# A change to a kernel

A Trainium2 kernel in raw Bass. Each change is traced through the code before it is run; then its result is given, and at the end why.

## The inputs

The reference program's inputs, by name, type and shape:

~~~text
L0_attn_x: float32 [2, 1024, 128]
L0_attn_Wq: float32 [128, 128]
L0_attn_Wk: float32 [128, 128]
L0_attn_Wv: float32 [128, 128]
L0_attn_Wf: float32 [128, 128]
L0_attn_bf: float32 [128]
L0_attn_Wg: float32 [128, 128]
L0_attn_Wout: float32 [128, 128]
L0_attn_gamma: float32 [128]
L0_attn_beta: float32 [128]
L0_ffn_W1: float32 [512, 128]
L0_ffn_b1: float32 [512]
L0_ffn_W2: float32 [128, 512]
L0_ffn_b2: float32 [128]
L1_attn_W_attn: float32 [128, 256]
L1_attn_b_attn: float32 [256]
L1_attn_W_k2: float32 [128, 128]
L1_attn_b_k2: float32 [128]
L1_attn_W_proj: float32 [128, 128]
L1_attn_b_proj: float32 [128]
L1_ffn_Wr: float32 [8, 128]
L1_ffn_br: float32 [8]
L1_ffn_W1: float32 [8, 512, 128]
L1_ffn_b1: float32 [8, 512]
L1_ffn_W2: float32 [8, 128, 512]
L1_ffn_b2: float32 [8, 128]
L2_attn_ln_gamma: float32 [128]
L2_attn_ln_beta: float32 [128]
L2_attn_Wq: float32 [128, 1024]
L2_attn_Wk: float32 [128, 1024]
L2_attn_Wv: float32 [128, 1024]
L2_attn_Wo: float32 [1024, 128]
L2_ffn_w_up: float32 [512, 128]
L2_ffn_w_down: float32 [128, 512]
L3_attn_lmlg: float32 [128]
L3_attn_theta: float32 [128]
L3_attn_last_conv_init: float32 [128]
L3_ffn_norm_g: float32 [128]
L3_ffn_norm_b: float32 [128]
L3_ffn_slot_g: float32 [128]
L3_ffn_slot_b: float32 [128]
L3_ffn_scale: float32 [1]
L3_ffn_slot_embeds: float32 [16, 64, 128]
L3_ffn_Wg: float32 [16, 128, 256]
L3_ffn_bg: float32 [16, 256]
L3_ffn_Wu: float32 [16, 128, 256]
L3_ffn_bu: float32 [16, 256]
L3_ffn_Wd: float32 [16, 256, 128]
L3_ffn_bd: float32 [16, 128]
~~~

## The kernel

This version passes the check below. Parts that the changes do not touch are left out, as marked.

~~~python
from contextlib import ExitStack
import numpy as np
import concourse.bass as bass
from concourse import mybir
F32 = mybir.dt.float32
F32R = mybir.dt.float32r
BF16 = mybir.dt.bfloat16
ALU = mybir.AluOpType
ACT = mybir.ActivationFunctionType
AX = mybir.AxisListType.X
P = 128
D = 128
BATCH, SEQ = 2, 1024
TOK = BATCH * SEQ
NT = TOK // P
TPB = SEQ // P
CH = 512
NCH = TOK // CH
TPC = CH // P
# ... lines 20 to 25 left out
class Stage:
    def __init__(self, nc, name):
        self.nc, self.name, self.stack, self.sems = nc, name, ExitStack(), []
# ... lines 29 to 35 left out
    def sb(self, name, shape, dt=F32):
        return self.stack.enter_context(self.nc.sbuf_tensor(f"{self.name}_{name}", shape, dt))
    def ps(self, name, shape, dt=F32):
        return self.stack.enter_context(self.nc.psum_tensor(f"{self.name}_{name}", shape, dt))
    def sem(self, name):
        self.sems.append(self.nc.alloc_semaphore(name=f"{self.name}_{name}"))
        return self.sems[-1]
class Chain:
    def __init__(self, eng, sem, first=0):
        self.eng, self.sem, self.first, self.n = eng, sem, first, 0
    def step(self, ins):
        ins.then_inc(self.sem, 1)
        self.n += 1
        self.eng.wait_ge(self.sem, self.first + self.n)
class Count:
    def __init__(self, i, times, plus):
        self.i, self.times, self.plus = i, times, plus
# ... lines 53 to 62 left out
def wait(eng, sem, value):
    if not (isinstance(value, int) and value <= 0):
        eng.wait_ge(sem, at_turn(value))
# ... lines 66 to 68 left out
def per_feature(row, tiles):
    return row.unsqueeze(1).to_broadcast([P, tiles, row.shape[1]])
def normalise(nc, C, name, src, dst, dstT=None, again=None, gamma=None, beta=None, columns=None, tiles=NT):
    HALF = tiles // 2
    with Stage(nc, name) as S:
# ... lines 74 to 81 left out
        own, normed, turned_ok, stored = S.sem("own"), S.sem("normed"), S.sem("turned_ok"), S.sem("stored")
        with nc.Block() as block:
# ... lines 84 to 130 left out
            if dstT is not None:
# ... lines 132 to 139 left out
                def _(act):
                    for g in range(tiles // TPC):
# ... lines 142 to 145 left out
                        else:
                            act.activation(dstT[:, at], turned[:, g, :], ACT.Identity, bias=columns[:, 1:2],
                                           scale=columns[:, 0:1]).then_inc(stored, 1)
def begin(nc, C, I, E, blank, weights, pairs, X):
    NW = 2 * len(weights)
    with Stage(nc, "begin") as S:
# ... lines 152 to 162 left out
        w_loaded, loaded, made = S.sem("w_loaded"), S.sem("loaded"), S.sem("made")
        cleared, numbered, tabled = S.sem("cleared"), S.sem("numbered"), S.sem("tabled")
        own, summed, totalled = S.sem("own"), S.sem("summed"), S.sem("totalled")
        below_ok, signed_ok, turned_ok = S.sem("below_ok"), S.sem("signed_ok"), S.sem("turned_ok")
        with nc.Block() as block:
# ... lines 168 to 215 left out
            def _(dve):
# ... lines 217 to 235 left out
                for w in range(NW):
                    dve.wait_ge(below_ok, w + 1)
                    dve.scalar_tensor_tensor(out=sign[:, w, :], in0=raw[:, w, :], scalar=cut[:, w:w + 1], in1=below[:, w, :],
                                             op0=ALU.is_gt, op1=ALU.subtract).then_inc(signed_ok, 1)
# ... lines 240 to 257 left out
def ffn(nc, C, name, X, xnT, up, down, b1, b2, fetch=None):
    with Stage(nc, name) as S:
# ... lines 260 to 271 left out
        with nc.Block() as block:
# ... lines 273 to 307 left out
            def _(act):
# ... lines 309 to 313 left out
                for c in range(NCH):
                    for m in range(MFF):
                        wait(act, up_ready, c * MFF + m + 1)
                        wait(act, low_done, (c - 1) * MFF + m + 1)
                        act.activation(whole[:, m, :], p_up[:, m, :], ACT.Gelu, bias=b1[:, m:m + 1]).then_inc(gelu_done, 1)
# ... lines 319 to 325 left out
            def _(dve):
# ... lines 327 to 332 left out
                def split(c):
                    at = slice(c * CH, (c + 1) * CH)
                    wait(dve, x_high, c + 1)
                    dve.tensor_tensor(xT[1][:, at], xnT[:, at], xT[0][:, at].bitcast(F32), ALU.subtract).then_inc(x_split, 1)
                split(0)
                split(1)
                for c in range(NCH):
                    for m in range(MFF):
                        wait(dve, high_done, c * MFF + m + 1)
                        dve.tensor_tensor(hidden[c % 2][1][:, m, :], whole[:, m, :], hidden[c % 2][0][:, m, :].bitcast(F32),
                                          ALU.subtract).then_inc(low_done, 1)
# ... lines 344 to 351 left out
def ffn_rms(nc, C, name, X, xnT, up, down, fetch=None):
    G = NT // TPC
    with Stage(nc, name) as S:
# ... lines 355 to 358 left out
        sums, root, scale = S.sb("sums", [P, NT]), S.sb("root", [P, NT]), S.sb("scale", [P, NT])
# ... lines 360 to 366 left out
        with nc.Block() as block:
# ... lines 368 to 423 left out
            def _(pool):
                chain = Chain(pool, own_pool)
                for g in range(G):
# ... lines 427 to 431 left out
                    pool.tensor_tensor(scale[:, at], root[:, at], C.neg_one[:, 0:TPC], ALU.pow).then_inc(scale_ready, 1)
            @block.vector
            def _(dve):
                def split(c):
                    at = slice(c * CH, (c + 1) * CH)
                    wait(dve, x_high, c + 1)
                    dve.tensor_tensor(xT[1][:, at], xnT[:, at], xT[0][:, at].bitcast(F32), ALU.subtract).then_inc(x_low, 1)
# ... lines 439 to 459 left out
H, HD = 16, 8
class ScanWeights:
    def __init__(self, S):
        self.W = {n: S.sb(n, [P, D]) for n in ("Wq", "Wk", "Wv", "Wf", "Wg", "Wout")}
        self.gamma, self.beta, self.bf = S.sb("gamma", [P, D]), S.sb("beta", [P, D]), S.sb("bf", [P, 1])
        self.loaded = S.sem("scan_loaded")
def fetch_scan(sp, I, G):
    for n in G.W:
        sp.dma_start(G.W[n][:, :], I[f"L0_attn_{n}"]).then_inc(G.loaded, 16)
    sp.dma_start(G.bf[:, :], I["L0_attn_bf"].unsqueeze(1)).then_inc(G.loaded, 16)
    sp.dma_start(G.gamma[:, :], I["L0_attn_gamma"].partition_broadcast(P)).then_inc(G.loaded, 16)
    sp.dma_start(G.beta[:, :], I["L0_attn_beta"].partition_broadcast(P)).then_inc(G.loaded, 16)
def gated_scan_mixer(nc, C, G, X, xn, xnT):
    with Stage(nc, "mix0") as M:
        mixed = M.sb("mixed", [P, NT, D])
        W, gamma, beta, bf, Wg, Wout = G.W, G.gamma, G.beta, G.bf, G.W["Wg"], G.W["Wout"]
        with Stage(nc, "scan") as S:
            krep_w = S.sb("krep_w", [P, HD, D])
            qrep_w = S.sb("qrep_w", [P, HD, D])
            with nc.Block() as block:
                @block.vector
                def _(dve):
                    dve.wait_ge(G.loaded, 16 * 9)
# ... lines 483 to 489 left out
def scan_over_tokens(nc, C, S, W, bf, krep_w, qrep_w, xnT, mixed):
# ... lines 491 to 506 left out
    with nc.Block() as block:
        @block.tensor
        def _(pe):
            with pe.Fori(0, BATCH) as b:
# ... lines 511 to 515 left out
                def k_of(j):
                    if j == 0:
                        pe.wait_ge(v_stored, b + 1)
                    else:
                        pe.wait_ge(vk_done, b * HD + j - 1)
                    product(p_k[j % 2], krep_w[:, j, :]).then_inc(k_ready, 1)
                def q_of(j):
                    if j == 0:
                        pe.wait_ge(g_stored, b + 1)
                    else:
                        pe.wait_ge(sq_done, b * HD + j)
                    product(p_q, qrep_w[:, j, :]).then_inc(q_ready, 1)
                pe.wait_ge(sq_done, b * HD)
# ... lines 529 to 532 left out
                for j in range(HD):
# ... lines 534 to 538 left out
                    pe.wait_ge(sq_done, b * HD + j + 1)
# ... lines 540 to 544 left out
        def _(act):
            with act.Fori(0, BATCH) as b:
                act.wait_ge(vk_done, b * HD)
# ... lines 548 to 550 left out
                act.activation(gT[:, :], p_q[:, :], ACT.Sigmoid, bias=bf[:, 0:1]).then_inc(g_stored, 1)
                act.wait_ge(summed, (b + 1) * HD)
# ... lines 553 to 555 left out
        def _(dve):
            with dve.Fori(0, BATCH) as b:
# ... lines 558 to 560 left out
                for j in range(HD):
                    dve.wait_ge(k_ready, b * HD + j + 1)
                    dve.tensor_tensor(vk[:, :], vT[:, :], p_k[j % 2][:, :], ALU.mult).then_inc(vk_done, 1)
                    dve.wait_ge(vk_done, b * HD + j + 1)
                    dve.tensor_tensor_scan(state[:, :], gT[:, :], vk[:, :], 0.0, ALU.mult, ALU.add).then_inc(own, 1)
                    dve.wait_ge(own, b * HD + j + 1)
                    dve.wait_ge(q_ready, b * HD + j + 1)
                    if j >= 2:
                        dve.wait_ge(summed, b * HD + j - 1)
                    else:
                        dve.wait_ge(summed, b * HD)
                    dve.tensor_tensor(sq[j % 2][:, :], state[:, :], p_q[:, :], ALU.mult).then_inc(sq_done, 1)
def gate_and_project(nc, C, X, xnT, mixed, Wg, Wout):
    G = NT // TPC
# ... lines 575 to 633 left out
class Experts:
    def __init__(self, nc, S):
        self.W1T = S.sb("W1T", [P, NEXP, DFF])
        self.W2T = S.sb("W2T", [P, NEXP, MFF, D])
        self.b1 = S.sb("b1", [P, NEXP * DFF])
        self.b2 = S.sb("b2", [P, NEXP * D])
        self.WrT = S.sb("WrT", [P, NEXP])
        self.br = S.sb("br", [P, NEXP])
        self.rank = S.sb("rank", [P, NEXP])
        self.before = S.sb("before", [P, P])
        self.same = S.sb("same", [P, NEXP, NT])
        self.multiples = S.sb("multiples", [P, NT])
        self.tiles = S.sb("tiles", [P, NSL])
        self.rows = {n: nc.dram_tensor(f"moe_{n}_rows", [NSL * P, ROW], F32, kind="Internal") for n in "ab"}
        self.results = nc.dram_tensor("moe_results", [TOK + NSL * P, D], F32, kind="Internal")
        self.fetched, self.blanked = S.sem("fetched"), S.sem("blanked")
def fetch_experts(sp, I, E, raw1, raw2):
    for e in range(0, NEXP, 2):
        two = slice(e, e + 2)
# ... lines 653 to 689 left out
def moe_ffn(nc, C, E, name, X, xn, xnT):
# ... lines 691 to 694 left out
    with Stage(nc, name) as S:
# ... lines 696 to 702 left out
        earlier = S.sb("earlier", [P, NEXP, NT])
# ... lines 704 to 735 left out
        with nc.Block() as block:
            @block.sync
            def _(sp):
# ... lines 739 to 745 left out
                for b in range(BATCH):
                    sp.dma_start(y[:, b * TPB:(b + 1) * TPB, :],
                                 results[b * SEQ:(b + 1) * SEQ, :].rearrange("(t p) d -> p t d", p=P)).then_inc(y_loaded, 16)
# ... lines 749 to 815 left out
            def _(act):
# ... lines 817 to 820 left out
                for g in range(NT // TPC):
                    t = slice(g * TPC, (g + 1) * TPC)
                    act.copy(sent_rows[:, t, 0:D], xn[:, t, :]).then_inc(copied, 1)
# ... lines 824 to 832 left out
            def _(dve):
# ... lines 834 to 846 left out
                dve.tensor_tensor(earlier[:, :, :], upto[:, :, :], pick[:, :, :], ALU.subtract).then_inc(summed, 1)
# ... lines 848 to 884 left out
                dve.wait_ge(y_loaded, 16 * BATCH)
                for b in range(BATCH):
                    t = slice(b * TPB, (b + 1) * TPB)
                    dve.scalar_tensor_tensor(out=X[:, t, :], in0=y[:, t, :], scalar=0.5, in1=X[:, t, :],
                                             op0=ALU.mult, op1=ALU.add)
UNITS = BATCH * H
NP = 3
VW = HD + 1
PAIRS = ((0, 0), (0, 1), (0, 2), (1, 0), (1, 1), (2, 0))
KR = len(PAIRS) * HD
NM = 2
KM = KR + NM
# ... lines 897 to 929 stand in the diff
            def _(sp):
                sp.dma_start(W[:, 0:2, :].rearrange("p a d -> p (a d)"), I["L1_attn_W_attn"]).then_inc(loaded, 16)
                sp.dma_start(W[:, 2, :], I["L1_attn_W_k2"]).then_inc(loaded, 16)
                sp.dma_start(bias[:, 0:2], I["L1_attn_b_attn"].rearrange("(a p) -> p a", p=P),
                             allow_slow_non_contiguous=True).then_inc(loaded, 16)
                sp.dma_start(bias[:, 2:3], I["L1_attn_b_k2"].unsqueeze(1)).then_inc(loaded, 16)
                sp.dma_start(out_bias[:, :], I["L1_attn_b_proj"].partition_broadcast(P)).then_inc(loaded, 16)
                sp.dma_start(shifted[0:112, :, :], xn[1:113, :, :]).then_inc(shifted_ok, 16)
                sp.dma_start(shifted[112:127, :, :], xn[113:128, :, :]).then_inc(shifted_ok, 16)
                sp.dma_start(shifted[127:128, 0:NT - 1, :], xn[0:1, 1:NT, :]).then_inc(shifted_ok, 16)
                sp.dma_start(shifted[127:128, NT - 1, :], xn[0:1, 0, :]).then_inc(shifted_ok, 16)
                for n, name in enumerate(("q", "k", "k2")):
                    sp.wait_ge(split, NCH * (n + 1))
# ... lines 943 to 950 stand in the diff
                pe.wait_ge(loaded, 80)
                for n in range(3):
                    for c in range(NCH):
                        i = n * NCH + c
                        if i >= 2:
                            pe.wait_ge(stored, i - 1)
                        pe.matmul(p[:, i % 2, :], W[:, n, :], xnT[:, c * CH:(c + 1) * CH],
                                  start=True, stop=True).then_inc(ready, 1)
            @block.scalar
            def _(act):
                act.wait_ge(biased, 1)
                for i in range(N):
                    n = i // NCH
# ... lines 964 to 971 stand in the diff
                chain = Chain(dve, own)
                dve.tensor_scalar(bias_s[:, 0:1], bias[:, 0:1], SCALE, None, ALU.mult)
                dve.tensor_copy(bias_s[:, 1:3], bias[:, 1:3]).then_inc(biased, 1)
                for i in range(N):
                    n, c = i // NCH, i % NCH
                    col = slice(c * CH, (c + 1) * CH)
# ... lines 978 to 992 stand in the diff
                for i in range(2):
                    rows = slice(i * 64, (i + 1) * 64)
                    for half in range(2):
                        pool.affine_select(out=halves[rows, half, :], in_=halves[rows, half, :], compare_op=ALU.not_equal,
                                           fill=1.0, base=64 * half, pattern=[[-1, P]], channel_multiplier=1)
                        for form in range(3):
                            pool.affine_select(out=masks[rows, form, half, :], in_=masks[rows, form, half, :],
                                               compare_op=ALU.is_ge, fill=-BIG, base=64 * half - min(form, 1),
                                               pattern=[[-1, P]], channel_multiplier=1).then_inc(masked, 1)
                pool.wait_ge(masked, 12)
                for i in range(2):
                    pool.memset(masks[i * 64:i * 64 + 1, 1, 0, 0:1], 0.0).then_inc(masked, 1)
                pool.wait_ge(masked, 14)
                pool.tensor_copy(ident16[:, :], C.ident[:, :])
                for n in range(2):
                    pool.memset(V[n][:, :, :, HD:VW], 1.0)
# ... lines 1009 to 1018 stand in the diff
def group_at(n):
    qc, kt = GROUPS[n]
    q0 = max(kt * P, qc * CH)
    return qc, kt, q0, (qc + 1) * CH - q0
def diagonals(quad, n):
    return quad * TPB + (n if n < TPC else n - TPC) + 1
# ... lines 1025 to 1032 stand in the diff
    timed += [(-LEAD + 0.3, "M", 0), (-LEAD + 5.2, "T", 0)]
    timed += [(QH * (n + 1) + 3.4, "V", n) for n in range(NG)]
    for qc, n in enumerate((TPC - 1, NG - 1)):
        timed += [(QH * (n + 1) + 4.9, "C", qc), (QH * (n + 1) + 9.1, "Y", qc)]
    SCHEDULE = [(what, n, -int(at // NE)) for at, what, n in sorted(timed, key=lambda x: x[0] % NE)]
# ... lines 1038 to 1045 stand in the diff
        max_parts = max_all[:, 0:NM * QH * TPB].rearrange("p (a i j t) -> p a i j t", a=NM, i=2, j=2)
        max_rows = S.sb("max_rows", [NM * QH * TPB, P], BF16)
        e = S.sb("e", [P, 3, QH, CH])
        y = S.sb("y", [P, 2, CH])
        recip = S.sb("recip", [P, 2, TPC, QH])
# ... lines 1051 to 1058 stand in the diff
        y_copied, recip_done, first_masked, errors_done = (S.sem("y_copied"), S.sem("recip_done"), S.sem("first_masked"),
                                                           S.sem("errors_done"))
# ... lines 1061 to 1080 stand in the diff
                        for i in range(2):
# ... lines 1082 to 1096 stand in the diff
                    strict = int(m >= QUADS)
                    kt, buf = GROUPS[n][1], (m * NG + n) % 3
                    wait(pool, e_done, m * NE + (n + 1) * QH)
                    ins = pool.affine_select(out=e[:, buf, :, 0:P], in_=e[:, buf, :, 0:P], compare_op=ALU.is_ge, fill=0.0,
                                             base=-strict, pattern=[[0, QH], [1, P]], channel_multiplier=-1)
                    if strict and kt == 0:
                        ins.then_inc(first_masked, 1)
                        wait(pool, first_masked, m - QUADS + 1)
                        ins = pool.memset(e[0:1, buf, :, 0:1], 1.0)
                    ins.then_inc(e_masked, 1)
                def errors(m):
                    b, h0 = m * QH // H, m * QH % H
                    tiles, cols = slice(b * TPB, (b + 1) * TPB), slice(h0 * HD, (h0 + QH) * HD)
                    wait(pool, slot_read, SLOT["Y", 1, m] + 1)
                    pool.tensor_tensor(V[1][:, m * QH:(m + 1) * QH, :, 0:HD],
# ... lines 1112 to 1122 stand in the diff
                    wait(pe, slot_read, SLOT[entry] - 1)
                    return p_s[SLOT[entry] % 2]
                def scores(m, s):
                    (g, c), pair = UNITS_S[s]
                    if s == 0:
                        wait(pe, loaded[m % SETS], (m // SETS + 1) * (4 * NP * 16))
                    slot = free_slot(("S", s, m))
                    n, w = m % SETS, min((g + 1) * P - c * CH, CH)
                    form = 0 if m < QUADS else 2 if g else 1
                    for j in (0, 1) if pair is None else (pair,):
                        at = j * w if pair is None else 0
                        for i in range(2):
                            rows = slice(i * 64, i * 64 + KR)
                            mm = pe.matmul(slot[:, i, at:at + w], q[rows, n, j, g * P:(g + 1) * P],
                                           k_[rows, n, j, c * CH:c * CH + w], start=True, stop=False, skip_group_check=True)
                        if (c == 1) == (g >= TPC):
                            for half in range(2):
                                for i in range(2):
                                    rows = slice(i * 64, i * 64 + 64)
# ... lines 1142 to 1145 left out
                def turn_max(m):
                    wait(pe, max_split, m + 1)
                    slot = free_slot(("T", 0, m))
                    pe.transpose(slot[:, 0, 0:P // 2].bitcast(BF16), max_all[:, :], ident16[:, :]).then_inc(slot_filled, 1)
                def exp_scores(m, i):
# ... lines 1151 to 1157 left out
                    pe.matmul(p_e[at % 3][:, 0:w], k_[rows, n, j // 2, kt * P:(kt + 1) * P], q[rows, n, j // 2, q0:q0 + w],
                              start=True, stop=True).then_inc(e_scores, 1)
                def times_values(m, n):
                    qc, kt, q0, w = group_at(n)
                    unit = m % QUADS * QH
                    if kt == 0:
                        wait(pe, y_copied, m * 2 + qc + 1)
                    if n == 0 and m >= QUADS:
                        wait(pe, errors_done, m - QUADS + 1)
                    wait(pe, e_done, m * NE + (n + 1) * QH)
                    if kt * P >= qc * CH:
                        wait(pe, e_masked, diagonals(m, n))
                    for j in range(QH):
                        mm = pe.matmul(p_y[32 * j:32 * j + VW, q0 - qc * CH:q0 - qc * CH + w],
                                       V[m // QUADS][:, unit + j, kt, :], e[:, (m * NG + n) % 3, j, 0:w],
                                       start=(kt == 0), stop=(kt == qc * TPC + TPC - 1), skip_group_check=True,
                                       tile_position=(0, 32 * j))
                    mm.then_inc(pv_done, 1)
                def turn_result(m, qc):
                    wait(pe, y_copied, m * 2 + qc + 2)
                    slot = free_slot(("Y", qc, m))
# ... lines 1179 to 1185 stand in the diff
                    elif what == "V":
                        times_values(m, n)
                    elif what == "S":
                        scores(m, n)
                    elif what == "T":
                        turn_max(m)
                    elif what == "Y":
                        turn_result(m, n)
            @block.scalar
            def _(act):
                def exponential(m, i):
                    n, j = i // QH, i % QH
                    qc, kt, q0, w = group_at(n)
                    at = m * NE + i
                    wait(act, e_scores, at + 1)
# ... lines 1201 to 1203 left out
                def copy_result(m, qc):
                    wait(act, pv_done, m * NG + (TPC, NG)[qc])
                    if m:
                        wait(act, slot_filled, SLOT["Y", qc, m - 1] + 1)
# ... lines 1208 to 1214 left out
            def _(dve):
# ... lines 1216 to 1229 left out
                def split_max(m):
# ... lines 1231 to 1239 left out
                    dve.tensor_tensor(rest_max[:, :, :, :], whole, max_parts[:, 0, :, :, :], ALU.subtract).then_inc(max_own, 1)
                    wait(dve, max_own, m * 3 + 3)
                    dve.tensor_copy(max_parts[:, 1, :, :, :], rest_max[:, :, :, :]).then_inc(max_split, 1)
                def copy_max(m):
                    k = SLOT["T", 0, m]
                    wait(dve, slot_filled, k + 1)
                    wait(dve, max_sent, m * (NM * 2 * 16))
                    dve.tensor_copy(max_rows[:, :], p_s[k % 2][0:NM * QH * TPB, 0, 0:P // 2].bitcast(BF16)
                                    ).then_inc(slot_read, 1)
                def divide(m, qc):
                    k, quad = SLOT["Y", qc, m], m % QUADS
                    b, h0 = quad * QH // H, quad * QH % H
                    wait(dve, slot_filled, k + 1)
                    p = p_s[k % 2][:, 0, :].rearrange("p (t j w) -> p t j w", t=TPC, j=QH)
                    dve.reciprocal(recip[:, qc, :, :], p[:, :, :, HD]).then_inc(recip_done, 1)
                    wait(dve, recip_done, m * 2 + qc + 1)
                    tiles = slice(b * TPB + qc * TPC, b * TPB + (qc + 1) * TPC)
                    dve.tensor_tensor(Y[m // QUADS][:, tiles, h0 * HD:(h0 + QH) * HD].rearrange("p t (j d) -> p t j d", d=HD),
# ... lines 1258 to 1267 stand in the diff
                    elif what == "M":
                        split_max(m)
                    elif what == "T":
                        copy_max(m)
                    elif what == "Y":
                        divide(m, n)
def project_out(nc, C, I, X, Y):
    G = NT // TPC
    with Stage(nc, "mix1_out") as S:
        W = S.sb("W", [P, D])
        totalT = S.sb("totalT", [P, TOK])
        p_turn = S.ps("p_turn", [P, 2, CH])
        p_out = S.ps("p_out", [P, 2, CH])
        loaded, cleared, summed = S.sem("loaded"), S.sem("cleared"), S.sem("summed")
        turned, stored, ready, added = S.sem("turned"), S.sem("stored"), S.sem("ready"), S.sem("added")
        with nc.Block() as block:
            @block.sync
            def _(sp):
                sp.dma_start(W[:, :], I["L1_attn_W_proj"]).then_inc(loaded, 16)
            @block.gpsimd
            def _(pool):
                for b in range(BATCH):
                    pool.memset(Y[1][0:1, b * TPB, :], 0.0).then_inc(cleared, 1)
            @block.vector
            def _(dve):
                dve.wait_ge(cleared, BATCH)
                for g in range(G):
                    t = slice(g * TPC, (g + 1) * TPC)
                    dve.tensor_tensor(Y[0][:, t, :], Y[0][:, t, :], Y[1][:, t, :], ALU.add).then_inc(summed, 1)
# ... lines 1297 to 1302 left out
            def _(pe):
                def turn(g):
                    pe.wait_ge(summed, g + 1)
                    if g >= 2:
                        pe.wait_ge(stored, g - 1)
# ... lines 1308 to 1311 left out
                pe.wait_ge(loaded, 16)
                for g in range(G):
                    if g + 1 < G:
                        turn(g + 1)
                    pe.wait_ge(stored, g + 1)
# ... lines 1317 to 1324 left out
            def _(act):
                for g in range(G):
                    act.wait_ge(turned, g + 1)
                    act.copy(totalT[:, g * CH:(g + 1) * CH], p_turn[:, g % 2, :]).then_inc(stored, 1)
AH, AD = 16, 64
DIST0 = SEQ - P
HEADS = BATCH * AH
HC = CH // AD
SLOTS = 4
class HeadWeights:
    def __init__(self, nc, S):
        self.Wv = S.sb("Wv", [P, AH * AD])
        self.wqk = [S.sb(f"wqk{k}", [P, 2 * AD]) for k in range(SLOTS)]
        self.wo = [S.sb(f"wo{k}", [P, D]) for k in range(SLOTS)]
        self.v_loaded = S.sem("v_loaded")
        self.loaded = [S.sem(f"loaded{k}") for k in range(SLOTS)]
def fetch_head(sp, I, G, u):
    k, head = u % SLOTS, slice(u % AH * AD, (u % AH + 1) * AD)
    for half, W in enumerate((I["L2_attn_Wq"], I["L2_attn_Wk"])):
        cols = slice(half * AD, (half + 1) * AD)
        sp.dma_start(G.wqk[k][:, cols], W[:, head]).then_inc(G.loaded[k], 16)
        sp.dma_start(G.wo[k][cols, :], I["L2_attn_Wo"][head, :]).then_inc(G.loaded[k], 16)
# ... lines 1347 to 1354 left out
def alibi_heads(nc, C, I, G, xnT, X):
# ... lines 1356 to 1358 left out
    with Stage(nc, "mix2_h") as S:
        Wv, wqk, wo, v_loaded, loaded, dist = G.Wv, G.wqk, G.wo, G.v_loaded, G.loaded, C.dist
        V = [S.sb(f"V{k}", [P, HC, TPB, AD]) for k in range(2)]
# ... lines 1362 to 1365 left out
        k2 = [S.sb(f"k2_{k}", [P, SEQ], F32R) for k in range(2)]
        bias = [S.sb(f"bias{k}", [P, DIST0 + SEQ]) for k in range(2)]
# ... lines 1368 to 1387 left out
        with nc.Block() as block:
# ... lines 1389 to 1414 left out
            def _(pe):
                def project(u, c):
                    if c == 0:
                        wait(pe, loaded[u % SLOTS], (u // SLOTS + 1) * 64)
# ... lines 1419 to 1427 left out
                def values(n):
                    at = n // TPB // 2 * SEQ + n % TPB * P
                    col = n // TPB % 2 * CH
# ... lines 1431 to 1439 left out
                    pe.matmul(value_bank(n)[:, :], xnT[:, at:at + P], Wv[:, col:col + CH], start=True, stop=True).then_inc(v_ready, 1)
# ... lines 1441 to 1527 left out
            def _(act):
# ... lines 1529 to 1549 left out
                def exp_tile(u, t):
# ... lines 1551 to 1554 left out
                    act.activation(weights[g % 3][:, :], weights[g % 3][:, :], ACT.Exp, bias=neg_max[:, g % 4:g % 4 + 1],
                                   scale=-1.0, accum_out=sums[u % 2][:, t:t + 1]).then_inc(x_done, 1)
# ... lines 1557 to 1584 left out
            def _(dve):
# ... lines 1586 to 1628 left out
                for k in range(2):
                    dve.memset(k2[k][AD:P, :].bitcast(F32), 0.0).then_inc(padded, 1)
# ... lines 1631 to 1651 left out
def resonant_mixer(nc, C, X, xn):
    with Stage(nc, "mix3") as S:
# ... lines 1654 to 1665 left out
        with nc.Block() as block:
            @block.scalar
            def _(act):
                chain = Chain(act, own_act)
                chain.step(act.activation(gamma[:, :], lmlg, ACT.Exp))
                act.activation(gamma[:, :], gamma[:, :], ACT.Exp, scale=-1.0).then_inc(decayed, 1)
# ... lines 1672 to 1674 left out
            def _(dve):
# ... lines 1676 to 1685 left out
                dve.tensor_scalar(angle[:, :], angle[:, :], -1.0, float(np.pi / 2), ALU.mult, ALU.add).then_inc(reduced, 1)
# ... lines 1687 to 1709 left out
SLOT = 64
# ... lines 1711 to 1715 left out
class SlotExperts:
    def __init__(self, nc, S):
        self.raw = S.sb("raw", [P, ST, D])
        self.wg = S.sb("wg", [P, SE, SFF])
        self.wu = S.sb("wu", [P, SE, SFF])
        self.wd = S.sb("wd", [P, SE * MSF, D])
        self.bd = S.sb("bd", [P, ST, D])
        self.b_rows = S.sb("b_rows", [2 * SE * MSF, P])
        self.b_cols = S.sb("b_cols", [P, 2 * SE * MSF])
        self.fetched = S.sem("fetched")
# ... lines 1726 to 1777 left out
def softmax_apply(nc, C, name, into, X, xn, xnT, x_parts, se_parts, slotsT, eout):
# ... lines 1779 to 1781 left out
    USES = []
# ... lines 1783 to 1789 left out
    with Stage(nc, name) as S:
# ... lines 1791 to 1801 left out
        doubled, recip_done, w_ready, w_read = S.sem("doubled"), S.sem("recip_done"), S.sem("w_ready"), S.sem("w_read")
        z_ready, z_stored = S.sem("z_ready"), S.sem("z_stored")
        with nc.Block() as block:
            @block.tensor
            def _(pe):
                def scores(i):
                    b, t = i // TPB, i % TPB
                    wait(pe, exp_done, i - 1)
                    for c in range(2):
                        if into:
                            wait(pe, x_low, 2 * b + c + 1)
                        for x, y in PASSES:
                            rows_of, columns_of = (se_parts[x], x_parts[y]) if into else (x_parts[x], se_parts[y])
                            row = t * P if into else i * P
# ... lines 1816 to 1827 left out
                def free_bank(entry):
                    k = USE[entry]
                    if k >= 2:
                        what, i = USES[k - 2]
                        wait(pe, w_read if what == "W" else z_stored, i + 1)
# ... lines 1833 to 1894 left out
            def _(dve):
# ... lines 1896 to 1905 left out
                def store_turned(i):
                    wait(dve, t_ready, 2 * i + 2)
                    wait(dve, w_ready, i - 1)
                    dve.tensor_copy(turned[i % 2][:, CH:SEQ], p_t[1][:, :]).then_inc(t_second, 1)
                def invert(i):
# ... lines 1911 to 1913 left out
                    if not into:
                        dve.tensor_scalar(total[:, at], total[:, at], 2.0, None, ALU.mult).then_inc(doubled, 1)
                        wait(dve, doubled, i + 1)
# ... lines 1917 to 1940 left out
def slot_experts(nc, C, E, name, slotsT, eout):
    K = 4
    with Stage(nc, name) as S:
# ... lines 1944 to 1948 left out
        down_done, stored = S.sem("down_done"), S.sem("stored")
        def bias(which, e, m):
# ... lines 1951 to 2005 left out
def build_program(nc, I, out):
    with ExitStack() as stack:
        class C:
            pass
        def sb(name, shape, dt=F32):
            return stack.enter_context(nc.sbuf_tensor(name, shape, dt))
        C.ident = sb("ident", [P, P])
        C.ones = sb("ones", [P, P])
        C.zeros = sb("zeros", [P, P])
        C.half = sb("half", [P, NT])
        C.neg_half = sb("neg_half", [P, NT])
        C.rms_eps = sb("rms_eps", [P, NT])
        C.neg_one = sb("neg_one", [P, NT])
        X = sb("X", [P, NT, D])
        xn = sb("xn", [P, NT, D])
        xnT = sb("xnT", [P, TOK])
        ROWS = ("L3_ffn_norm_g", "L3_ffn_norm_b", "L3_ffn_slot_g",
                "L3_ffn_slot_b", "L3_attn_lmlg", "L3_attn_theta", "L3_attn_last_conv_init")
        C.rows = sb("rows", [P, len(ROWS), D])
        C.row = {r: C.rows[:, n, :] for n, r in enumerate(ROWS)}
        b1, b2 = sb("ffn0_b1", [P, MFF]), sb("ffn0_b2", [D, 1])
        C.scale = sb("scale", [P, 1])
        C.columns = sb("columns", [P, 2])
        C.dist = sb("dist", [P, DIST0 + SEQ])
# ... lines 2030 to 2036 left out
        with Stage(nc, "moe") as M:
            E = Experts(nc, M)
            with Stage(nc, "ffn0") as S:
# ... lines 2040 to 2042 left out
                G = ScanWeights(S)
# ... lines 2044 to 2061 left out
        with Stage(nc, "ffn2") as S:
            layer_norm("ln2a", again="rms")
            G = HeadWeights(nc, S)
# ... lines 2065 to 2080 left out
def store_outputs(nc, X, out):
    with Stage(nc, "store_x") as S:
        stored = S.sem("stored")
# ... lines 2084 to 2113 left out
~~~

## The check

Each version is built for the chip and then run in the instruction-level simulator with its race detector on. The run must end, and the outputs must be finite and agree with the reference within bounds. A version can fail by a data race, a semaphore race, a deadlock, NaN or inf, wrong values, a read of memory that it has not written, or a refusal by the build. The simulator fills memory that was never written with NaN and refuses most reads of bytes that still belong to an earlier tile. The race detector takes semaphore waits and drains, with what follows from them, as order. Queue order serves between TensorE's matmuls and transposes, except in the row-tile case below; on another engine it does not order a compute instruction's write after an earlier compute instruction's read, whatever the distance. It also counts as data races, when nothing orders them, two engines on one PSUM bank and 32-partition quadrant, reads included; two matmuls from different row tiles of one tiling mode into one bank and quadrant; and two Pool instructions in which different Q7 cores both read or both write the same 16 partitions, the cores being counted from each operand's start partition. A wait on an engine's compute instruction covers its earlier compute instructions. Most reads of SBUF or PSUM bytes last written under another tensor's name are refused, padding included.

## Change 1, to the kernel above

~~~diff
--- before.py
+++ after.py
@@ -897,33 +897,59 @@
 QH = 4
 QUADS = UNITS // QH
 SETS = 3
+class QuadSets:
+    def __init__(self, M, parts):
+        self.parts = parts
+        self.q = M.sb("qs", [P, SETS, 2, SEQ], BF16)
+        self.k = M.sb("ks", [P, SETS, 2, SEQ], BF16)
+        self.loaded = [M.sem(f"loaded{k}") for k in range(SETS)]
+def fetch_quad(sp, Q, m):
+    n, quad = m % SETS, m % QUADS
+    k_parts = Q.parts["k" if m < QUADS else "k2"]
+    for i in range(2):
+        heads = slice(quad * QH + 2 * i, quad * QH + 2 * i + 2)
+        row = i * 64
+        for a in range(NP):
+            width = (NP - a) * HD
+            sp.dma_start(Q.q[row:row + width, n, :, :].rearrange("p j s -> p (j s)"),
+                         Q.parts["q"][a, :, heads, :].rearrange("d j s -> d (j s)").unsqueeze(0).to_broadcast([NP - a, HD, 2 * SEQ])
+                         ).then_inc(Q.loaded[n], 16)
+            sp.dma_start(Q.k[row:row + width, n, :, :].rearrange("p j s -> p (j s)"),
+                         k_parts[0:NP - a, :, heads, :].rearrange("a d j s -> (a d) (j s)")).then_inc(Q.loaded[n], 16)
+            row += width
 def stacked_attention_mixer(nc, C, I, X, xn, xnT):
     with Stage(nc, "mix1") as M:
         parts = {n: nc.dram_tensor(f"mix1_{n}", [NP, HD, UNITS, SEQ], BF16, kind="Internal") for n in ("q", "k", "k2")}
         V = [M.sb(f"V{n}", [P, UNITS, TPB, VW]) for n in range(2)]
         shifted = M.sb("shifted", [P, NT, D])
-        Y = [M.sb(f"Y{n}", [P, NT, D]) for n in range(2)]
+        both = M.sb("both", [P, 2, NT, D])
+        Y = [both[:, n, :, :] for n in range(2)]
+        sets = QuadSets(M, parts)
+        out_bias = M.sb("out_bias", [P, D])
         masks = M.sb("masks", [P, 3, 2, P], BF16)
         halves = M.sb("halves", [P, 2, P], BF16)
         ident16 = M.sb("ident16", [P, P], BF16)
-        project_and_split(nc, C, I, X, xn, xnT, parts, V, shifted, masks, halves, ident16)
-        causal_attention(nc, C, parts, V, Y, shifted, masks, halves, ident16)
+        project_and_split(nc, C, I, xn, xnT, parts, V, both, sets, out_bias, shifted, masks, halves, ident16)
+        causal_attention(nc, C, X, sets, out_bias, V, Y, shifted, masks, halves, ident16)
         project_out(nc, C, I, X, Y)
-def project_and_split(nc, C, I, X, xn, xnT, parts, V, shifted, masks, halves, ident16):
+def project_and_split(nc, C, I, xn, xnT, parts, V, both, sets, out_bias, shifted, masks, halves, ident16):
+    PAIR = float(np.array([0x3F803F80], np.uint32).view(np.float32)[0])
     SCALE = float(HD) ** -0.5
     with Stage(nc, "mix1_proj") as S:
         W = S.sb("W", [P, 3, D])
         bias = S.sb("bias", [P, 3])
         bias_s = S.sb("bias_s", [P, 3])
-        out_bias = S.sb("out_bias", [P, D])
         full = [S.sb(f"full{k}", [P, CH]) for k in range(2)]
         rest = [S.sb(f"rest{k}", [P, CH]) for k in range(2)]
-        split_parts = S.sb("split_parts", [P, NP, 3, TOK], BF16)
+        outer = S.sb("outer", [P, NP * TOK], BF16)
+        inner = both[:, :, :, :].rearrange("p n t d -> p (n t d)").bitcast(BF16)
+        def split_part(a, n, at):
+            return (inner if n == 1 else outer)[:, a * TOK + at.start:a * TOK + at.stop]
         p = S.ps("p", [P, 2, CH])
         loaded, biased, shifted_ok, cleared = S.sem("loaded"), S.sem("biased"), S.sem("shifted_ok"), S.sem("cleared")
         ready, stored, split = S.sem("ready"), S.sem("stored"), S.sem("split")
         own, rest_ready = S.sem("own"), S.sem("rest_ready")
-        sent, masked, doubled = S.sem("sent"), S.sem("masked"), S.sem("doubled")
+        sent, masked, ones_set = [S.sem(f"sent{n}") for n in range(3)], S.sem("masked"), S.sem("ones_set")
         N = 3 * NCH
         with nc.Block() as block:
             @block.sync
@@ -943,8 +969,14 @@
                     for a in range(NP):
                         for b in range(BATCH):
                             sp.dma_start(parts[name][a, :, b * H:(b + 1) * H, :].rearrange("d h s -> h d s"),
-                                         split_parts[:, a, n, b * SEQ:(b + 1) * SEQ]).then_inc(sent, 16)
-                sp.wait_ge(sent, 16 * 3 * NP * BATCH)
+                                         split_part(a, n, slice(b * SEQ, (b + 1) * SEQ))).then_inc(sent[n], 16)
+                    if name == "k":
+                        sp.wait_ge(ones_set, 2)
+                        for k in range(2):
+                            sp.wait_ge(sent[k], 16 * NP * BATCH)
+                        fetch_quad(sp, sets, 0)
+                fetch_quad(sp, sets, 1)
+                sp.wait_ge(sent[2], 16 * NP * BATCH)
                 sp.wait_ge(shifted_ok, 64)
             @block.tensor
             def _(pe):
@@ -964,8 +996,12 @@
                     act.wait_ge(ready, i + 1)
                     if i >= 2:
                         act.wait_ge(rest_ready, i - 1)
-                    act.activation(full[i % 2][:, :], p[:, i % 2, :], ACT.Identity, bias=bias_s[:, n:n + 1],
-                                   scale=SCALE if n == 0 else 1.0).then_inc(stored, 1)
+                    if i == 2 * NCH:
+                        act.wait_ge(sent[0], 16 * NP * BATCH)
+                    scale, c = SCALE if n == 0 else 1.0, i % NCH
+                    act.activation(full[i % 2][:, :], p[:, i % 2, :], ACT.Identity, bias=bias_s[:, n:n + 1], scale=scale)
+                    act.activation(split_part(0, n, slice(c * CH, (c + 1) * CH)), p[:, i % 2, :], ACT.Identity,
+                                   bias=bias_s[:, n:n + 1], scale=scale).then_inc(stored, 1)
             @block.vector
             def _(dve):
                 dve.wait_ge(loaded, 80)
@@ -978,15 +1014,18 @@
                     dve.wait_ge(stored, i + 1)
                     if i >= 2:
                         dve.wait_ge(split, i - 1)
-                    chain.step(dve.tensor_copy(split_parts[:, 0, n, col], full[i % 2][:, :]))
-                    dve.tensor_tensor(rest[i % 2][:, :], full[i % 2][:, :], split_parts[:, 0, n, col], ALU.subtract
+                    dve.tensor_tensor(rest[i % 2][:, :], full[i % 2][:, :], split_part(0, n, col), ALU.subtract
                                       ).then_inc(rest_ready, 1)
                     dve.wait_ge(rest_ready, i + 1)
-                    chain.step(dve.tensor_copy(split_parts[:, 1, n, col], rest[i % 2][:, :]))
-                    dve.tensor_tensor(split_parts[:, 2, n, col], rest[i % 2][:, :], split_parts[:, 1, n, col],
+                    chain.step(dve.tensor_copy(split_part(1, n, col), rest[i % 2][:, :]))
+                    dve.tensor_tensor(split_part(2, n, col), rest[i % 2][:, :], split_part(1, n, col),
                                       ALU.subtract).then_inc(split, 1)
             @block.gpsimd
             def _(pool):
+                for row in (32, 96):
+                    pool.memset(sets.k[row:row + 32, :, :, :].rearrange("p n j s -> p (n j s)").bitcast(F32), PAIR
+                                ).then_inc(ones_set, 1)
+                pool.wait_ge(ones_set, 2)
                 pool.memset(halves[:, :, :], 0.0)
                 pool.memset(masks[:, :, :, :], 0.0).then_inc(cleared, 1)
                 pool.wait_ge(cleared, 1)
@@ -1009,10 +1048,6 @@
                 for b in range(BATCH):
                     pool.tensor_copy(V[0][:, b * H:(b + 1) * H, :, 0:HD],
                                      xn[:, b * TPB:(b + 1) * TPB, :].rearrange("p t (h d) -> p h t d", d=HD))
-                pool.wait_ge(loaded, 80)
-                for _ in range(2):
-                    pool.tensor_tensor(X[:, :, :], X[:, :, :], per_feature(out_bias[:, :], NT), ALU.add).then_inc(doubled, 1)
-                    pool.wait_ge(doubled, _ + 1)
 GROUPS = [(qc, kt) for qc in range(SEQ // CH) for kt in range((qc + 1) * TPC)]
 NG = len(GROUPS)
 NE = QH * NG
@@ -1025,8 +1060,8 @@
 UNITS_S = ([((0, 0), None), ((4, 1), None), ((1, 0), None), ((5, 1), None)]
            + [(chunk, p) for chunk in ((2, 0), (6, 1), (3, 0), (7, 1), (4, 0), (5, 0), (6, 0), (7, 0)) for p in range(2)])
 NS = len(UNITS_S)
-def causal_attention(nc, C, parts, V, Y, shifted, masks, halves, ident16):
-    LEAD = 13
+def causal_attention(nc, C, X, sets, out_bias, V, Y, shifted, masks, halves, ident16):
+    LEAD = 16
     STEPS = 2 * QUADS
     timed = [(i, "E", i) for i in range(NE)]
     timed += [(-NE - LEAD + NE * (s + 0.5) / NS, "S", s) for s in range(NS)]
@@ -1038,8 +1073,7 @@
     ORDER = [(what, n, m + ahead) for m in range(-2, STEPS + 2) for what, n, ahead in SCHEDULE if 0 <= m + ahead < STEPS]
     SLOT = {entry: k for k, entry in enumerate(x for x in ORDER if x[0] in "STY")}
     with Stage(nc, "mix1_a") as S:
-        q = S.sb("q", [P, SETS, 2, SEQ], BF16)
-        k_ = S.sb("k", [P, SETS, 2, SEQ], BF16)
+        q, k_, loaded = sets.q, sets.k, sets.loaded
         part_max = S.sb("part_max", [P, 2, 2, TPB + TPC])
         rest_max = S.sb("rest_max", [P, 2, 2, TPB])
         max_all = S.sb("max_all", [P, P], BF16)
@@ -1051,8 +1085,7 @@
         p_s = [S.ps(f"p_s{n}", [P, 2, CH]) for n in range(2)]
         p_e = [S.ps(f"p_e{n}", [P, CH]) for n in range(3)]
         p_y = S.ps("p_y", [P, CH])
-        set_up, cleared = S.sem("set_up"), S.sem("cleared")
-        loaded = [S.sem(f"loaded{k}") for k in range(SETS)]
+        set_up, biased = S.sem("set_up"), S.sem("biased")
         slot_filled, slot_read = S.sem("slot_filled"), S.sem("slot_read")
         max_own, max_split, max_sent = S.sem("max_own"), S.sem("max_split"), S.sem("max_sent")
         e_scores, e_done, e_masked, pv_done = S.sem("e_scores"), S.sem("e_done"), S.sem("e_masked"), S.sem("pv_done")
@@ -1061,20 +1094,6 @@
         with nc.Block() as block:
             @block.sync
             def _(sp):
-                def fetch(m):
-                    n, quad = m % SETS, m % QUADS
-                    wait(sp, e_scores, (m - SETS + 1) * NE)
-                    k_parts = parts["k" if m < QUADS else "k2"]
-                    for i in range(2):
-                        heads = slice(quad * QH + 2 * i, quad * QH + 2 * i + 2)
-                        row = i * 64
-                        for a in range(NP):
-                            width = (NP - a) * HD
-                            sp.dma_start(q[row:row + width, n, :, :].rearrange("p j s -> p (j s)"), parts["q"][a, :, heads, :].rearrange("d j s -> d (j s)")
-                                         .unsqueeze(0).to_broadcast([NP - a, HD, 2 * SEQ])).then_inc(loaded[n], 16)
-                            sp.dma_start(k_[row:row + width, n, :, :].rearrange("p j s -> p (j s)"),
-                                         k_parts[0:NP - a, :, heads, :].rearrange("a d j s -> (a d) (j s)")).then_inc(loaded[n], 16)
-                            row += width
                 def send(m):
                     wait(sp, slot_read, SLOT["T", 0, m] + 1)
                     for a in range(NM):
@@ -1082,15 +1101,14 @@
                             row = (a * 2 + i) * 2 * TPB
                             sp.dma_start(q[i * 64 + KR + a:i * 64 + KR + a + 1, m % SETS, :, :],
                                          max_rows[row:row + 2 * TPB, :]).then_inc(max_sent, 16)
-                wait(sp, set_up, 1)
-                for m in range(SETS):
-                    fetch(m)
+                fetch_quad(sp, sets, 2)
                 send(0)
                 for m in range(STEPS):
                     if m + 1 < STEPS:
                         send(m + 1)
                     if m + SETS < STEPS:
-                        fetch(m + SETS)
+                        wait(sp, e_scores, (m + 1) * NE)
+                        fetch_quad(sp, sets, m + SETS)
             @block.gpsimd
             def _(pool):
                 def mask(m, n):
@@ -1112,11 +1130,14 @@
                                        shifted[:, tiles, cols].rearrange("p t (j d) -> p j t d", d=HD),
                                        Y[0][:, tiles, cols].rearrange("p t (j d) -> p j t d", d=HD),
                                        ALU.subtract).then_inc(errors_done, 1)
+                for k in range(2):
+                    pool.tensor_tensor(X[:, :, :], X[:, :, :], per_feature(out_bias[:, :], NT), ALU.add).then_inc(biased, 1)
+                    wait(pool, biased, k + 1)
                 for what, n, m in ORDER:
                     if what == "V" and GROUPS[n][1] * P >= GROUPS[n][0] * CH:
                         mask(m, n)
-                    elif what == "Y" and n == 1 and m < QUADS:
-                        errors(m)
+                    if what == "V" and n == TPC - 1 and 1 <= m <= QUADS:
+                        errors(m - 1)
             @block.tensor
             def _(pe):
                 def free_slot(entry):
@@ -1179,7 +1200,6 @@
                     for t in range(TPC):
                         mm = pe.transpose(slot[:, 0, t * P:(t + 1) * P], y[:, qc, t * P:(t + 1) * P], C.ident[:, :])
                     mm.then_inc(slot_filled, 1)
-                wait(pe, set_up, 1)
                 for what, n, m in ORDER:
                     if what == "E":
                         exp_scores(m, n)
@@ -1258,10 +1278,8 @@
                                       p[:, :, :, 0:HD], recip[:, qc, :, :].unsqueeze(3).to_broadcast([P, TPC, QH, HD]),
                                       ALU.mult).then_inc(slot_read, 1)
                 dve.memset(p_y[:, :], 0.0).then_inc(y_copied, 1)
-                dve.memset(max_all[:, :], 0.0)
-                dve.memset(k_[32:64, :, :, :], 1.0).then_inc(cleared, 1)
-                wait(dve, cleared, 1)
-                dve.memset(k_[96:P, :, :, :], 1.0).then_inc(set_up, 1)
+                dve.memset(max_all[:, :], 0.0).then_inc(set_up, 1)
+                wait(dve, set_up, 1)
                 for what, n, m in ORDER:
                     if what == "S":
                         maximum(m, n)
~~~

### Trace

1. Hunks in order.
- New `QuadSets`/`fetch_quad`: `qs`, `ks` (bf16 [128,3,2,1024]) and `loaded[0..2]` move to stage "mix1".
- Mixer: `both` [128,2,16,128] replaces two Y tensors, and Y become views; `out_bias` moves out.
- Projection buffers: `outer` for q and k2, `inner` (bytes of `both`) for k; `sent` becomes three semaphores, `ones_set` replaces `doubled`.
- Projection sync: per-part sends, then `fetch_quad` 0 and 1 early.
- Projection scalar: a second activation writes part 0; one wait on `sent[0]`.
- Projection vector: the part 0 copy goes.
- Projection gpsimd: `ks` ones through fp32 memsets; the X bias additions leave.
- Attention: LEAD 13 to 16, fetch 2 only, X additions on gpsimd, `errors` moved, `set_up` waits dropped, ones memsets dropped.

2. Shapes of the views. `both` has 2*16*128 = 4096 fp32 per partition, or 8192 bf16. `inner` uses a*2048+2048 up to 6144, in bounds. `outer` is exactly 6144. `Y[n]` is `both[:, n, :, :]`, so `Y[1][0:1, b * TPB, :]` and `Y[0][:, t, :]` index the same shapes as before. `inner` is a view of `both`, so the tensor name stays one.

3. Space. Projection loses 36864 - 12288 = 24576 bytes of parts and gains 12288 + 12288 = 24576 bytes of sets: net zero. Attention grows by `out_bias`, 512 bytes. `project_out` now keeps 25088 more bytes, but its own stage holds only W and `totalT` (8704 bytes), where attention holds `e` alone at 24576 besides. The peak moves by 512 bytes; the full total cannot be formed.

4. Is `outer` overwritten for k2 while the q sends still read it? i=8 is the first k2 trip, and act executes `act.wait_ge(sent[0], 16 * NP * BATCH)`, 96, which six DMAs of 16 supply. All six must complete, as the Trainium skill requires for DMA counts. Act then writes part 0 and increments `stored` to 9. DVE writes parts 1 and 2 only after `dve.wait_ge(stored, i + 1)`, so it inherits that order. DVE's own old reads at i=0..3 are covered by `split` >= 7 at i=8; its reads of part 0 are covered for act by `rest_ready` >= 7. The buffer is safe.

5. Could that wait deadlock? SP sends q after `split` >= 4, which needs only i=0..3. For k it needs `split` >= 8, i=4..7, none of which waits on `sent`. The later `ones_set` wait is met by two pool memsets that wait on nothing. No cycle.

6. Two activations per trip. The first writes `full[i % 2]` without an increment; the second writes part 0 and increments `stored`. The second does not read `full`, so no same-engine read-after-write exists. A wait on the second covers the first. PE reuses p bank i%2 after `stored` >= i-1, so both reads of trip i-2 are finished. At i=2, `rest_ready` >= 1 means DVE's subtraction has read `full[0]`. At i=11, `rest_ready` >= 10 covers i=9. Both activations use the same scale and bias, so the remainder `full - part0` is consistent, whatever the rounding.

7. DVE chain: one `own` step per trip now, and `Chain` counts its own steps, so waits go 1..12. `rest[i % 2]` is rewritten after `split` >= i-1, which covers trip i-2. Closed.

8. Ones in `ks`. 0x3F803F80 is two bf16 1.0 values. The view is 6144 bf16, or 3072 fp32, in SBUF, which GpSimd may write. The two memsets cover 32..63 and 96..127. With cores counted from the start, core 0 writes 32..47 and 96..111: distinct partitions. The next memset, of `halves` from partition 0, would put core 2 on 32..47; `pool.wait_ge(ones_set, 2)` stands between. Rows 48 and 49 (KR and KR+1) and 112, 113 thus hold 1.0.

9. Does a fetch collide with these memsets? Rows per i are 24+16+8 = 48, so 0..47 and 64..111. They overlap 32..47 and 96..111, but SP waits `ones_set` 2 before `fetch_quad(0)`; fetches 1 and 2 follow on SP. The ones rows are never refetched.

10. Do early fetches read unfinished DRAM? Quads 0 and 1 are below QUADS = 8 and use `q` and `k`. SP waits `sent[0]` and `sent[1]` at 96 each first. `k2` is first used by m=8, after `sp.wait_ge(sent[2], 16 * NP * BATCH)` in the previous block.

11. The fetches of sets 0 and 1 may still fly when the projection block ends. Targets and semaphores belong to stage "mix1", which stays open. One fetch is 2*3*2 = 12 DMAs, 192 counts, and PE waits `(m // SETS + 1) * (4 * NP * 16)` = 192 at m=0, 1, 2. Fetch 3 adds to `loaded[0]` only after `e_scores` >= 48, which follows PE's first wait. Last: m=15 uses set 0, waits 1152, its sixth fetch. No premature count.

12. Reuse of `both` as Y: `inner` is read by the k sends, finished by `sent[1]` before SP leaves the block. Divides write Y in the next block. The Stage and Block exits are left out; the passing kernel already hands V and `shifted` across the same boundary, so the same boundary carries these.

13. Dropped `set_up` waits. SP's wait protected the old `k_` memsets, now covered by step 9. PE reads `max_all` after `max_split`, and DVE waits `set_up` 1 before any split. PE first writes `p_y` after `y_copied` >= 1, which the DVE memset gives at `times_values(0, 0)`. Nothing loses its order.

14. X additions. `out_bias` is under `loaded`, and both PE and DVE wait 80 in the projection, before the block boundary. The second addition follows `wait(pool, biased, 1)`, and 2 follows. X still gets the bias twice, as before; no attention line printed touches X otherwise.

15. Could moved `errors` deadlock? At m=1, pool handles V(3) at 19.4, masks it, then waits for Y(1,0), placed at 57.1 - 48 = 9.1 of step 1. Y(1,0) needs V(11,0) at 3.4 and the copy at 4.9; pool's mask for V(11,0) is earlier. V(0..2) of m=1 also have earlier masks. At m=8, `errors(7)` comes last; all eight run. PE needs `errors_done` 1 at m=8 and 8 at m=15, supplied by steps 1 to 8. Every waited item precedes in the order. Both Y halves are divided by then: Y(0) is earlier on DVE.

16. LEAD 16. S times are -62.8 to -17.2, M -15.7, T -10.8. All shift by 3 together, so M(m) still precedes S(m+1,0) at -14.8. Ahead is at most 2 and the loop starts at -2, so m=0 keeps all its entries; V(11) and Y(1) have ahead -1, met at m=16. SLOT is computed from the same ORDER on every engine. S(3,0) falls at step 1, 33.2; its fetch waits `e_scores` 48, the end of step 0, after `send(1)` whose T is at step 0, 37.2. No cycle. SP's refetch wait `(m + 1) * NE` for m+SETS equals the old `(m - SETS + 1) * NE`, so `send(3)` also follows the reads of set 0.

17. Weighing. No fault was found. The riskiest access is k2 overwriting `outer` under the q sends, closed by `act.wait_ge(sent[0], 16 * NP * BATCH)`; next is the early fetch over the ones, closed by `sp.wait_ge(ones_set, 2)`. What remains is the unseen stage exit and the fp32 view of the bf16 `ks`. The forecast is a pass.

Verdict before the run: it passes the check (chance of passing: 87 in 100).

### Result

The version passed the check. It also gave the right result on a Trainium2 chip.

## Why change 1 passed

A near version failed with a data race:

~~~text
RaceCondition: Serialization hazard (Pool instruction with Q7 core 0 writing SBUF partitions 32-47 then Pool instruction with Q7 core 2 writing SBUF partitions 32-47): the earlier instruction is Pool instruction #132 and engine Pool is only synchronized with Pool instructions through #131 when the current instruction issues; two Q7 cores both reading, or both writing, the same 16 SBUF partitions at the same time can corrupt data and hang the Pool engine (seen on trn2 hardware). Make the Pool engine wait for the earlier instruction's completion before it issues the current one.
Earlier instruction:
[cut]
~~~

From that version to this one:

~~~diff
--- before.py
+++ after.py
@@ -1026,4 +1026,5 @@
                     pool.memset(sets.k[row:row + 32, :, :, :].rearrange("p n j s -> p (n j s)").bitcast(F32), PAIR
                                 ).then_inc(ones_set, 1)
+                pool.wait_ge(ones_set, 2)
                 pool.memset(halves[:, :, :], 0.0)
                 pool.memset(masks[:, :, :, :], 0.0).then_inc(cleared, 1)
~~~

The change moves the ones into `pool.memset(sets.k[row:row + 32, ...` with `row` 32 and 96, at the head of the Pool queue. The next instruction, `pool.memset(halves[:, :, :], 0.0)`, starts at partition 0. The message gives the deciding rule: two Q7 cores must not both write the same 16 partitions unless Pool waits for the earlier instruction. Cores count from the operand's start, so core 0 writes 32-47 in the first memset and core 2 writes them in the `halves` memset. The tensors differ; the partitions do not. The Trainium skill adds that consecutive Pool instructions are no barrier between cores.

`pool.wait_ge(ones_set, 2)` closes this. It covers both memsets, and so also 96-111, where core 0 meets core 6 (the printed message does not report that pair).

The near version differs only by this line. Its message names core 0, then core 2, on 32-47, with Pool synchronized through #131 and not #132. Likely #132 is the memset with `row` 32 and the later one is `halves`; the later instruction is cut off.

The other narrow place is k2 overwriting `outer`. `act.wait_ge(sent[0], 16 * NP * BATCH)` waits for 96, which is all six q sends.

The trace in hindsight. The forecast was right. Step 8 decided it: it put core 0 and core 2 on 32..47 and closed the pair with `pool.wait_ge(ones_set, 2)`, the very line the near version lacked. The counts recompute: 96 for `sent[0]`, 192 per fetch, 1152 at m=15, -62.8 to -17.2 for S. Step 12, and the boundary in steps 11 and 14, rested on left-out Stage and Block code. The pass settles, for this build, the two doubts that step 17 left open: the stage exit, and writing the bf16 `ks` through an fp32 view. The right result on the chip agrees.

To carry over. When Pool memsets that start at different partitions are put next to each other, map each operand's Q7 cores from its own start partition, and look for a completion wait between any two in which different cores write the same 16 partitions, even when the tensors differ.
